# A change to a kernel

A Trainium2 kernel in raw Bass. Each change is traced through the code before it is run; then its result is given, and at the end why.

## The inputs

From the reference program:

~~~python
kernel_name = 'mk_xattn_seq_d1_seqx_r4_30b351'
~~~

The reference program's inputs, by name, type and shape:

~~~text
x: float32 [128, 128, 320]
ctx_2048: float32 [128, 128, 512]
L0_xattn_to_q_w: float32 [320, 320]
L0_xattn_to_k_w: float32 [512, 320]
L0_xattn_to_v_w: float32 [512, 320]
L0_xattn_to_k_object_w: float32 [512, 320]
L0_xattn_to_v_object_w: float32 [512, 320]
L0_xattn_to_k_others_w: float32 [512, 320]
L0_xattn_to_v_others_w: float32 [512, 320]
L0_xattn_to_k_ip_w: float32 [512, 320]
L0_xattn_to_v_ip_w: float32 [512, 320]
L0_xattn_to_out_w: float32 [320, 320]
L0_xattn_to_out_b: float32 [320]
~~~

## The kernel

This version passes the check below. Parts that the changes do not touch are left out, as marked.

~~~python
import concourse.bass as bass
from concourse import mybir
from contextlib import ExitStack
B, S, T = 128, 128, 128
C, CA = 320, 512
H = 20
D = C // H
SEGS = [(0, 77), (77, 81), (81, 85), (85, 128)]
NSEG = len(SEGS)
SCALE = 1.0 / float(D) ** 0.5
P = 128
NB = 4
G = B // NB
RG = 32
NRG = P // RG
UH = 16
UNITS = [(0, 0), (1, 0), (2, None), (0, 1), (1, 1)]
NU = len(UNITS)
PT_OF = [0, 1, 2, 0, 1]
QH = 4
NCH = UH // QH
VW = 2 * D
CK = CA // P
CX = 3
MKV = 2 * C // P
MK = 3
CT = C - 2 * P
SMALL = [1, 2]
LARGE = [0, 3]
W0 = SEGS[0][1] + SEGS[0][1] % 2
SA, SE = SEGS[SMALL[0]][0], SEGS[SMALL[-1]][1]
NSM = SE - SA
N_SMALL = len(SMALL) * MKV
N_CONSTS = 2
N_PADS = 3
FIRST = [("q", 0), ("q", 1), ("q", 2), ("kv", 0), ("kv", 1), ("kv", 2)]
SEQ = [("kv", 3), ("kv", 4), ("q", 0), ("v", 0), ("v", 1), ("q", 1), ("kv", 0), ("q", 2), ("kv", 1), ("v", 2),
       ("v", 3), ("kv", 2)]
LAST = [job for job in SEQ if job not in FIRST]
BANKS = [("kv", 3), ("kv", 4), ("y", 0), ("q", 0), ("v", 0), ("y", 1), ("v", 1), ("q", 1), ("kv", 0), ("y", 2), ("q", 2),
         ("kv", 1), ("y", 3), ("v", 2), ("v", 3), ("kv", 2)]
RING = [("tr", 0, 0), ("tr", 0, 1), ("tr", 0, 2), ("tr", 0, 3),
# ... lines 43 to 46 left out
LAST_SLOTS = 5
def live(i, n):
    return not isinstance(i, int) or 0 <= i < n
def job_count(g, job):
    body = g - 1 if job in FIRST else g
    if isinstance(body, int) and body == -1:
        return FIRST.index(job) + 1
    order = LAST if isinstance(body, int) and body == G - 1 else SEQ
    return body * len(SEQ) + len(FIRST) + order.index(job) + 1
def bank_of(g, job):
    if isinstance(g, int) and g == 0 and job in FIRST:
        return FIRST.index(job) % 2
    return BANKS.index(job) % 2
def unit_of(g, n):
    return (g + n // NU, n % NU) if n >= 0 else (g - 1, n + NU)
def place_of(s, h):
    m, j, ab = h // 8, h % 8 // 2, h % 2
    if m < 2:
        return PT_OF[m + 3 * (s // 2)], 4 * j + 2 * (s % 2) + ab
    return PT_OF[2], 4 * (j + 2 * (s // 2)) + 2 * (s % 2) + ab
def xattn_kernel(nc: bass.Bass, x, xT, cT, cT_small, wq, wk, wv, wko, wvo, wkt, wvt, wki, wvi, wo, bo, out):
    fp32 = mybir.dt.float32
    fp32r = mybir.dt.float32r
    ALU = mybir.AluOpType
    ACT = mybir.ActivationFunctionType
    AX = mybir.AxisListType
    small_scr = nc.dram_tensor("small_scratch", [G, P, MKV * NB * NSM], fp32, kind="Internal").ap()
    with ExitStack() as stack:
        def sb(name, shape, dt=fp32):
            return stack.enter_context(nc.sbuf_tensor(name, shape, dt))
        def banks(name, n=1):
            return stack.enter_context(nc.psum_tensor(name, [P, n * 512], fp32))
        def sem(name):
            return stack.enter_context(nc.semaphore(name))
        x_raw = sb("x_raw", [P, CX, NB * S])
        x_hi = sb("x_hi", [P, CX, NB * S], fp32r)
        x_lo = sb("x_lo", [P, CX, NB * S], fp32r)
        c_in = sb("c_in", [P, CK, NB, T])
        c0 = [sb(f"c0_{i}", [P, CK, NB, W0], fp32r) for i in range(2)]
        x_res = sb("x_res", [P, 2, C])
        vT = sb("vT", [P, 3, NB, T])
        w_q2 = sb("w_q2", [P, 3, CT])
        w3 = sb("w3", [P, CK, 2 * C])
        w0 = [sb(f"w0_{i}", [P, CK, 2 * C], fp32r) for i in range(2)]
        w_q = [sb(f"w_q{i}", [P, 3, 2 * P], fp32r) for i in range(2)]
        w_o = [sb(f"w_o{i}", [P, 3, C], fp32r) for i in range(2)]
        small = sb("small", [P, MKV, NB, NSM])
        c_few = sb("c_few", [P, CK - 1, NB * B])
        ident = sb("ident", [P, P])
        ident_r = sb("ident_r", [P, P], fp32r)
        parity = sb("parity", [P, 2])
        q_T = [sb("q_T0", [P, NB * S]), sb("q_T1", [P, NB * S]), sb("q_T2", [P, NB // 2 * S])]
        k_T = [sb("k_T0", [P, 2, NB, T]), sb("k_T1", [P, 2, NB, T]), sb("k_T2", [P, 2, NB // 2, T])]
        m_seg = sb("m_seg", [P, UH, NSEG])
# ... lines 101 to 117 left out
        small_all = pT[:, :, :].rearrange("p h s -> p (h s)")[:, 0:G * MKV * NB * NSM]\
# ... lines 119 to 127 left out
        job_ps = [banks(f"job_ps{i}") for i in range(2)]
# ... lines 129 to 136 left out
        consts_made = sem("consts_made")
# ... lines 138 to 140 left out
        parity_made = sem("parity_made")
        v_pad_cleared = sem("v_pad_cleared")
        x_loaded = sem("x_loaded")
        c_loaded = sem("c_loaded")
# ... lines 145 to 153 left out
        small_freed = sem("small_freed")
        small_stored = sem("small_stored")
        small_rest_stored = sem("small_rest_stored")
        small_loaded = sem("small_loaded")
        job_filled = sem("job_filled")
        job_emptied = sem("job_emptied")
        k2_made = sem("k2_made")
        moved = [sem(f"moved{i}") for i in range(2)]
        res_loaded = [sem(f"res_loaded{i}") for i in range(2)]
        s_filled = sem("s_filled")
        max_reduced = sem("max_reduced")
# ... lines 165 to 181 left out
        def after(eng, s, value):
            if not isinstance(value, int) or value > 0:
                eng.wait_ge(s, value)
        def groups(eng, slot, begun=0):
            def body(g, at=0):
                for n in range(at, NU):
                    slot(g, n)
            body(0, begun)
            with eng.Fori(1, G - 3) as g:
                body(g)
            for g in range(G - 3, G):
                body(g)
            for n in range(LAST_SLOTS):
                slot(G, n)
        seg_w = [(wk, wv), (wko, wvo), (wkt, wvt), (wki, wvi)]
        N_W_Q = 3
        W_FIRST = [(wq_raw[:, 0:2, 0:2 * P], w_q[0][:, 0:2, :]), (wq_raw[P - CT:P, 2, 0:2 * P], w_q[0][P - CT:P, 2, :]),
                   (wq_raw[0:CT, 2, 0:2 * P], w_q[1][0:CT, 2, :])]
        W_SECOND = [(wq_raw[:, 0:2, 0:2 * P], w_q[0][:, 0:2, :], w_q[1][:, 0:2, :]),
                    (wq_raw[0:CT, 2, 0:2 * P], w_q[1][0:CT, 2, :], w_q[0][0:CT, 2, :])]
        @block.sync
        def _(sp):
            def load_c(g):
                if not (isinstance(g, int) and g == 0):
                    sp.wait_ge(job_filled, job_count(g - 1, ("kv", MKV - 1)))
                sp.dma_start(c_in[:, :, :, :].rearrange("p k b t -> p k (b t)"), cT[g]).then_inc(c_loaded, 16)
            def load_small(g):
                if isinstance(g, int) and g == 1:
                    sp.wait_ge(small_stored, 16)
                elif isinstance(g, int) and g == 2:
                    sp.wait_ge(small_rest_stored, 16)
                sp.dma_start(small[:, :, :, :].rearrange("p m b t -> p (m b t)"), small_scr[g]).then_inc(small_loaded, 16)
            def load_x(g):
                if not (isinstance(g, int) and g == 0):
                    sp.wait_ge(job_filled, job_count(g - 1, ("q", 2)))
                sp.dma_start(x_raw[:, :, :], xT[g]).then_inc(x_loaded, 16)
            def load_res(b, i):
                sp.dma_start(x_res[:, i, :], x[b]).then_inc(res_loaded[i], 16)
            def finish(g, s):
                b = g * NB + s
                if live(b, B):
                    sp.wait_ge(y_made, b + 1)
                    sp.dma_start(out[b], y[:, s % 2, :]).then_inc(y_stored[s % 2], 16)
                    if live(b + 2, B):
                        load_res(b + 2, s % 2)
            def move(g, u, half):
                n = g * NU + u
                at = half * UH // 2
                if half == 0:
                    sp.wait_ge(scaled, n + 1)
                after(sp, tr_filled, NCH * (n - 1) + NCH // 2 * (half + 1))
                sp.dma_start(probs_r[:, at:at + UH // 2, :].bitcast(fp32), probs[:, u * UH + at:u * UH + at + UH // 2, :])\
                  .then_inc(moved[half], 16)
            def load_w(dst, s, which, loaded):
                sp.dma_start(dst[:, :, which * C:(which + 1) * C],
                             seg_w[s][which].rearrange("(k p) c -> p k c", p=P)).then_inc(loaded, 16)
# ... lines 238 to 257 left out
            sp.dma_start(wo_raw[:, 0:2, :], wo[0:2 * P, :].rearrange("(k p) c -> p k c", p=P)).then_inc(w_o_loaded, 16)
            sp.dma_start(wo_raw[0:CT, 2, :], wo[2 * P:C, :]).then_inc(w_o_loaded, 16)
            sp.wait_ge(pads_made, N_PADS)
            sp.dma_start(wo_raw[CT:CT + 1, 2, :], bo.rearrange("(a c) -> a c", a=1)).then_inc(w_o_loaded, 16)
            move(0, 0, 0)
            move(0, 0, 1)
            sp.wait_ge(small_freed, N_SMALL)
            for i in range(2):
                load_res(i, i)
            sp.dma_start(small_scr[1], small_all[:, 1, :, :, :].rearrange("p m b t -> p (m b t)")).then_inc(small_stored, 16)
            sp.dma_start(small_scr[2:G].rearrange("g p n -> p g n"),
                         small_all[:, 2:G, :, :, :].rearrange("p g m b t -> p g (m b t)")).then_inc(small_rest_stored, 16)
            def body(g):
                if not (isinstance(g, int) and g == 0):
                    move(g - 1, 4, 0)
                    move(g - 1, 4, 1)
                if live(g + 1, G):
                    load_c(g + 1)
                    load_small(g + 1)
                if not (isinstance(g, int) and g == 0):
                    move(g, 0, 0)
                    move(g, 0, 1)
                finish(g - 1, 0)
                move(g, 1, 0)
                move(g, 1, 1)
                finish(g - 1, 1)
                move(g, 2, 0)
                move(g, 2, 1)
                finish(g - 1, 2)
                if live(g + 2, G):
                    load_x(g + 2)
                move(g, 3, 0)
                finish(g - 1, 3)
                move(g, 3, 1)
# ... lines 292 to 303 left out
        def _(pool):
            pool.memset(ident[:, :], 0.0).then_inc(consts_made, 1)
            pool.memset(vT[0:P - CT, 0, :, :], 0.0).then_inc(consts_made, 1)
            pool.wait_ge(consts_made, N_CONSTS)
            pool.affine_select(out=ident[:, :], in_=ident[:, :], compare_op=ALU.not_equal, fill=1.0, base=0,
                               pattern=[[-1, P]], channel_multiplier=1).then_inc(ident_made, 1)
            def c_low(g, i):
                pool.wait_ge(c_hi_made, (g - 1) * 2 + i + 1)
                a = 2 * i
                pool.tensor_tensor(c0[1][:, a:a + 2, :, :].rearrange("p k b t -> p (k b) t"),
                                   c_in[:, a:a + 2, :, 0:W0].rearrange("p k b t -> p (k b) t"),
                                   c0[0][:, a:a + 2, :, :].bitcast(fp32).rearrange("p k b t -> p (k b) t"), ALU.subtract)\
                    .then_inc(c_lo_made, 1)
            def x_low(g, k):
                pool.wait_ge(x_hi_made, (g - 1) * CX + k + 1)
                pool.tensor_tensor(x_lo[:, k, :], x_raw[:, k, :], x_hi[:, k, :].bitcast(fp32), ALU.subtract)\
                    .then_inc(x_lo_made, 1)
            def scale(g, u):
                n = g * NU + u
                pool.wait_ge(rl_made, n + 1)
                pr = probs[:, u * UH:(u + 1) * UH, :]
                r = rl[:, u, :, :]
                for s in LARGE:
                    a, e = SEGS[s]
                    pool.tensor_tensor(pr[:, :, a:e], pr[:, :, a:e], r[:, :, s:s + 1].broadcast_to((P, UH, e - a)), ALU.mult)
                v = pr[:, :, SA:SE].rearrange("p h (a t) -> p h a t", a=len(SMALL))
                rs = r[:, :, SMALL[0]:SMALL[-1] + 1].rearrange("p h (a t) -> p h a t", t=1)
                pool.tensor_tensor(v, v, rs.broadcast_to((P, UH, len(SMALL), NSM // len(SMALL))), ALU.mult)\
                    .then_inc(scaled, 1)
            def oT_low(g, s):
                b = g * NB + s
                pool.wait_ge(oT_hi_made, b + 1)
                pool.tensor_tensor(oT[1][:, s % 2, :, :], oT_raw[:, s % 2, :, :], oT[0][:, s % 2, :, :].bitcast(fp32),
                                   ALU.subtract).then_inc(oT_lo_made, 1)
            for n, (raw, first, second) in enumerate(W_SECOND):
                pool.wait_ge(w_hi_made, len(W_FIRST))
                after(pool, w_lo_made, n)
                pool.tensor_tensor(second, raw, first.bitcast(fp32), ALU.subtract).then_inc(w_lo_made, 1)
            for k in range(CX):
                x_low(1, k)
            for m in range(MKV):
                pool.wait_ge(w0_hi_made, m + 1)
                pool.tensor_tensor(w0[1][:, :, m * P:(m + 1) * P], w0_raw[:, :, m * P:(m + 1) * P],
                                   w0[0][:, :, m * P:(m + 1) * P].bitcast(fp32), ALU.subtract).then_inc(w0_lo_made, 1)
            pool.wait_ge(wo_hi_made, 1)
            pool.tensor_tensor(w_o[1][:, :, :], wo_raw[:, :, :], w_o[0][:, :, :].bitcast(fp32), ALU.subtract)\
                .then_inc(wo_lo_made, 1)
            def slot(g, n):
                if isinstance(g, int) and (g, n) == (0, 1):
                    pool.wait_ge(job_filled, job_count(0, ("kv", MKV - 1)))
                    pool.wait_ge(w0_lo_made, MKV)
                    pool.memset(v_flat, 0.0).then_inc(v_pad_cleared, 1)
                if n == 2 and live(g + 1, G):
                    c_low(g + 1, 1)
                if n in (0, 2) and live(g - 1, G):
                    oT_low(g - 1, n)
                if n == 0 and live(g - 1, G):
                    oT_low(g - 1, 1)
                if live(g, G):
                    scale(g, n)
                if n == 0:
                    if live(g + 1, G) and not (isinstance(g, int) and g == 0):
                        x_low(g + 1, 1)
                        x_low(g + 1, 2)
                if n == 1 and live(g + 1, G):
                    c_low(g + 1, 0)
                if n == 2 and live(g - 1, G):
                    oT_low(g - 1, 3)
                if n == 4 and live(g + 2, G):
                    x_low(g + 2, 0)
            groups(pool, slot)
        @block.scalar
        def _(act):
            def evacuate(g, job):
                kind, i = job
                ps = job_ps[bank_of(g, job)]
                tokens = ps[:, :].rearrange("p (b t) -> p b t", b=NB)
                act.wait_ge(job_filled, job_count(g, job))
                if kind == "v":
                    if isinstance(g, int) and (g, i) == (0, 0):
# ... lines 384 to 386 left out
                    act.activation(dst[:, :, 0:4:3, :], ps[:, P - CT:3 * P].rearrange("p (a e d) -> p a e d", e=2, d=D),
                                   ACT.Copy).then_inc(job_emptied, 1)
                elif kind == "q":
                    after(act, s_filled, (g - 1) * NU + (4, 5, 3)[i])
                    act.activation(q_T[i][:, :], ps[:, 0:(NB * S, NB * S, NB // 2 * S)[i]], ACT.Copy).then_inc(job_emptied, 1)
                elif i < 2:
                    after(act, s_filled, (g - 1) * NU + (4, 5)[i])
                    act.activation(k_T[i][:, 0, :, :], tokens, ACT.Copy, scale=parity[:, 0:1])
                    act.activation(k_T[i][:, 1, :, :], tokens, ACT.Copy, scale=parity[:, 1:2]).then_inc(job_emptied, 1)
                else:
                    act.activation(vT[:, i - 2, :, :], tokens, ACT.Copy).then_inc(job_emptied, 1)
            def evacuate_third(g, a):
                job = ("kv", 2)
                tokens = job_ps[bank_of(g, job)][:, :].rearrange("p (b t) -> p b t", b=NB)
                if a == 0:
                    act.wait_ge(job_filled, job_count(g, job))
                    after(act, s_filled, (g - 1) * NU + 3)
                for half in range(2):
                    at = half * CT
                    last = act.activation(k_T[2][at:at + CT, a, :, :], tokens[0:CT, 2 * half:2 * half + 2, :], ACT.Copy,
                                          scale=parity[0:CT, a:a + 1])
                last.then_inc(k2_made, 1)
            def evacuate_values(g):
                ps = job_ps[bank_of(g, ("kv", 2))]
                act.activation(vT[CT:P, 0, :, :], ps[CT:P, :].rearrange("p (b t) -> p b t", b=NB), ACT.Copy)\
                   .then_inc(job_emptied, 1)
            def c_high(g, i):
                act.wait_ge(c_loaded, (g + 1) * 16)
                act.activation(c0[0][:, 2 * i:2 * i + 2, :, :], c_in[:, 2 * i:2 * i + 2, :, 0:W0], ACT.Copy).then_inc(c_hi_made, 1)
            def x_high(g, k):
                if k == 0:
                    act.wait_ge(x_loaded, (g + 1) * 16)
                    if not (isinstance(g, int) and g == 1):
                        act.wait_ge(job_filled, job_count(g - 1, ("q", 1)))
                act.activation(x_hi[:, k, :], x_raw[:, k, :], ACT.Copy).then_inc(x_hi_made, 1)
            def exponent(g, u):
                act.wait_ge(shifted, g * NU + u + 1)
                pr = probs[:, u * UH:(u + 1) * UH, :]
                act.activation(pr, pr, ACT.Exp, scale=SCALE).then_inc(exp_done, 1)
            def copy_pT(g, n, q):
                gg, u = unit_of(g, n - 1)
                if not live(gg, G):
                    return
                act.wait_ge(tr_filled, NCH * (gg * NU + u) + q + 1)
                if q == 0:
                    if isinstance(gg, int) and (gg, u) == (0, 0):
                        act.wait_ge(small_stored, 16)
                        act.wait_ge(small_rest_stored, 16)
                    after(act, pv_filled, gg * NB + (0 if u < 3 else 2))
                h = PT_OF[u] * UH + q * QH
                ring = ring_ps[RING.index(("tr", n, q)) % 2]
                act.activation(pT[:, h:h + QH, :], ring[:, :].rearrange("p (h s) -> p h s", h=QH), ACT.Copy)\
# ... lines 439 to 452 left out
            def oT_high(g, s):
                b = g * NB + s
                act.wait_ge(oT_copied, b + 1)
                after(act, y_filled, b - 1)
                act.activation(oT[0][:, s % 2, :, :], oT_raw[:, s % 2, :, :], ACT.Copy).then_inc(oT_hi_made, 1)
# ... lines 458 to 562 left out
            def reduce_max(g, u):
                dve.wait_ge(s_filled, g * NU + u + 1)
                for k in LARGE:
                    a, e = SEGS[k]
                    dve.tensor_reduce(m_seg[:, :, k:k + 1], s_heads[:, :, a:e], axis=AX.X, op=ALU.max).then_inc(max_reduced, 1)
                dve.tensor_reduce(m_seg[:, :, SMALL[0]:SMALL[-1] + 1],
                                  s_heads[:, :, SA:SE].rearrange("p h (a t) -> p h a t", a=len(SMALL)),
                                  axis=AX.X, op=ALU.max).then_inc(max_reduced, 1)
# ... lines 571 to 585 left out
            def sum_up(g, u):
                n = g * NU + u
                pr = probs[:, u * UH:(u + 1) * UH, :]
                dve.wait_ge(exp_done, n + 1)
                after(dve, rl_made, n)
                for s in LARGE:
                    a, e = SEGS[s]
                    dve.tensor_reduce(l_seg[:, :, s:s + 1], pr[:, :, a:e], axis=AX.X, op=ALU.add)
                dve.tensor_reduce(l_seg[:, :, SMALL[0]:SMALL[-1] + 1],
                                  pr[:, :, SA:SE].rearrange("p h (a t) -> p h a t", a=len(SMALL)),
                                  axis=AX.X, op=ALU.add).then_inc(l_made, 1)
            def invert(g, u):
                n = g * NU + u
                dve.wait_ge(l_made, n + 1)
                after(dve, scaled, n - NU + 1)
                dve.reciprocal(rl[:, u, :, :], l_seg[:, :, :]).then_inc(rl_made, 1)
            def add_residual(g, s):
                b = g * NB + s
                ps = job_ps[bank_of(g, ("y", s))]
                dve.wait_ge(y_filled, b + 1)
                dve.wait_ge(res_loaded[s % 2], (g * (NB // 2) + s // 2 + 1) * 16)
                if isinstance(g, int) and g == 0 and s < 2:
                    dve.wait_ge(wo_lo_made, 1)
                after(dve, y_stored[s % 2], (g * (NB // 2) + s // 2) * 16)
                dve.tensor_tensor(y[:, s % 2, :], ps[:, 0:C], x_res[:, s % 2, :], ALU.add).then_inc(y_made, 1)
# ... lines 611 to 619 left out
            def copy_small(m):
                for i in range(len(SMALL)):
                    n = len(SMALL) * m + i
                    dve.wait_ge(small_filled, n + 1)
                    k = SEGS[SMALL[i]][0] - SA
                    dve.tensor_copy(small_all[:, :, m, :, k:k + NB].rearrange("p g b t -> p t g b"),
                                    ring_ps[n % 2][:, :].rearrange("p (t g b) -> p t g b", t=NB, g=G)).then_inc(small_freed, 1)
            def slot(g, n):
                nxt, u = unit_of(g, n + 1)
                if live(nxt, G):
                    reduce_max(nxt, u)
                    shift(nxt, u)
                if live(g, G):
                    sum_up(g, n)
                    invert(g, n)
                if n > 0 and live(g - 1, G):
                    add_residual(g - 1, n - 1)
# ... lines 637 to 649 left out
        def _(pe):
            def small_jobs(m):
                pe.wait_ge(c_few_loaded, 16 * 4)
                pe.wait_ge(w_few_loaded[0], 16 * len(SMALL))
                if m >= 2:
                    pe.wait_ge(w_few_loaded[1], 16 * len(SMALL))
                for i in range(len(SMALL)):
                    n = len(SMALL) * m + i
                    after(pe, small_freed, n - 1)
                    for k in range(CK):
                        few = (c_few[:, k, :] if k < CK - 1 else few_last) if i == 0 else few_a[:, k, :] if k < 2 else few_b[:, k - 2, :]
                        last = pe.matmul(ring_ps[n % 2][:, :], w_small[:, i, k, m * P:(m + 1) * P], few,
                                         start=(k == 0), stop=(k == CK - 1))
                    last.then_inc(small_filled, 1)
            def wait_bank(body, job):
                if isinstance(body, int) and body == -1:
                    after(pe, job_emptied, FIRST.index(job) - 1)
                    return
                at = BANKS.index(job)
                while True:
                    at -= 2
                    if at < 0:
                        at, body = at + len(BANKS), body - 1
                    kind, i = BANKS[at]
                    if isinstance(body, int) and body == -1:
                        pe.wait_ge(job_emptied, len(FIRST) - 1 + at % 2)
                        return
                    if kind == "y":
                        if live(body - 1, G):
                            pe.wait_ge(y_made, (body - 1) * NB + i + 1)
                            return
                    else:
                        group = body + 1 if BANKS[at] in FIRST else body
                        if live(group, G):
                            pe.wait_ge(job_emptied, job_count(group, BANKS[at]))
                            return
            def context_last(g, i):
                job = ("kv", i)
                wait_bank(g - 1 if job in FIRST else g, job)
                dst = job_ps[bank_of(g, job)][:, :].rearrange("p (b t) -> p b t", b=NB)
                if i == 0:
                    pe.wait_ge(c_loaded, (g + 1) * 16)
                if isinstance(g, int) and g == 0:
                    pe.wait_ge(w_kv_loaded[0], 16 * 2)
                    if i >= 2:
                        pe.wait_ge(w_kv_loaded[1], 16 * 2)
                a, e = SEGS[3]
                for k in range(CK):
                    pe.matmul(dst[:, :, a:e], w3[:, k, i * P:(i + 1) * P], c_in[:, k, :, a:e], start=(k == 0),
                              stop=(k == CK - 1))
            def context_first(g, i):
                job = ("kv", i)
                dst = job_ps[bank_of(g, job)][:, :].rearrange("p (b t) -> p b t", b=NB)
                m = slice(i * P, (i + 1) * P)
                if isinstance(g, int) and g == 0:
                    a, e = SEGS[0]
                    for k in range(CK):
                        pe.matmul(dst[:, :, a:e], w0_raw[:, k, m], c_in[:, k, :, a:e], start=(k == 0), stop=(k == CK - 1))
                    pe.wait_ge(small_freed, len(SMALL) * (i + 1))
                    few = small_all[:, 0, i, :, :]
                else:
                    if i == 0:
                        pe.wait_ge(c_lo_made, g * 2)
                        if isinstance(g, int) and g == 1:
                            pe.wait_ge(w0_lo_made, MKV)
                        pe.wait_ge(small_loaded, g * 16)
                    for k in range(CK):
                        for a, c in ((0, 0), (0, 1), (1, 0)):
                            pe.matmul(dst[:, :, 0:W0], w0[a][:, k, m], c0[c][:, k, :, :],
                                      start=(k == 0 and (a, c) == (0, 0)), stop=(k == CK - 1 and (a, c) == (1, 0)))
                    few = small[:, i, :, :]
                pe.matmul(dst[:, :, SA:SE], ident[:, :], few, start=True, stop=True).then_inc(job_filled, 1)
            def query(g, i):
                job = ("q", i)
                wait_bank(g - 1, job)
                ps = job_ps[bank_of(g, job)]
                if i == 2:
                    if isinstance(g, int) and g == 0:
                        pe.wait_ge(w_q2_loaded, 16 * 2)
                        pe.wait_ge(w_q2_padded, 1)
                    w = NB * S // 2
                    for k in range(3):
                        for half in range(2):
                            last = pe.matmul(ps[half * CT:(half + 1) * CT, 0:w], w_q2[:, k, :],
                                             x_raw[:, k, half * w:(half + 1) * w], start=(k == 0), stop=(k == 2))
                elif isinstance(g, int) and g == 0:
                    for k in range(3):
                        rows = P if k < 2 else CT
                        last = pe.matmul(ps[:, :], wq_raw[0:rows, k, i * P:(i + 1) * P], x_raw[0:rows, k, :],
                                         start=(k == 0), stop=(k == 2))
                else:
                    if i == 0:
                        if isinstance(g, int) and g == 1:
                            pe.wait_ge(w_lo_made, len(W_SECOND))
                        pe.wait_ge(x_lo_made, g * CX)
                    for k in range(2):
                        for a, c in ((0, 0), (0, 1), (1, 0)):
                            pe.matmul(ps[:, :], w_q[a][:, k, i * P:(i + 1) * P], (x_hi, x_lo)[c][:, k, :],
                                      start=(k == 0 and (a, c) == (0, 0)), stop=False)
                    for c in range(2):
                        last = pe.matmul(ps[:, :], w_q[0][:, 2, i * P:(i + 1) * P], (x_hi, x_lo)[c][:, 2, :],
                                         start=False, stop=(c == 1))
                last.then_inc(job_filled, 1)
            def turn_values(g, i):
                job = ("v", i)
                wait_bank(g, job)
                ps = job_ps[bank_of(g, job)]
                if i == 0:
                    pe.wait_ge(job_emptied, job_count(g, ("kv", MKV - 1)))
                for k in range(3):
                    last = pe.transpose(ps[:, k * P:(k + 1) * P], vT[:, k, i, :], ident[:, :])
                last.then_inc(job_filled, 1)
            def scores(g, u):
                m, pair = UNITS[u]
                if u < 2:
                    pe.wait_ge(job_emptied, job_count(g, ("kv", m)))
                elif u == 2:
                    pe.wait_ge(k2_made, 2 * g + 2)
                after(pe, shifted, g * NU + u)
                for s in range(2):
                    b = s if pair is None else 2 * pair + s
                    for j in range(NRG):
                        rows = slice(j * RG, (j + 1) * RG)
                        last = pe.matmul(s_rows[:, j, s, :, :], q_T[m][rows, b * S:(b + 1) * S], k_T[m][rows, :, b, :],
                                         start=True, stop=True)
                last.then_inc(s_filled, 1)
            def wait_ring(g, at):
                while True:
                    at -= 2
# ... lines 779 to 792 left out
            def transpose_p(g, n, q):
                gg, u = unit_of(g, n - 1)
                if not live(gg, G):
                    return
                at = RING.index(("tr", n, q))
                wait_ring(g, at)
                pe.wait_ge(moved[q // 2], (gg * NU + u + 1) * 16)
                for k in range(QH):
                    last = pe.transpose(ring_ps[at % 2][:, k * S:(k + 1) * S].bitcast(fp32r), probs_r[:, q * QH + k, :],
                                        ident_r[:, :])
                last.then_inc(tr_filled, 1)
# ... lines 804 to 819 left out
            def project(g, s):
                if not live(g - 1, G):
                    return
                wait_bank(g, ("y", s))
                ps = job_ps[bank_of(g, ("y", s))]
                if isinstance(g, int) and (g, s) == (1, 0):
                    pe.wait_ge(wo_lo_made, 1)
                pe.wait_ge(oT_lo_made, (g - 1) * NB + s + 1)
                for k in range(3):
                    for a, c in ((0, 0), (0, 1), (1, 0)):
                        last = pe.matmul(ps[:, 0:C], oT[a][:, s % 2, k, :], w_o[c][:, k, :],
                                         start=(k == 0 and (a, c) == (0, 0)), stop=(k == 2 and (a, c) == (1, 0)))
                last.then_inc(y_filled, 1)
            pe.wait_ge(w_q_loaded, 16 * N_W_Q)
            pe.wait_ge(x_loaded, 16)
            for i in range(3):
                query(0, i)
            pe.wait_ge(ident_made, 1)
            pe.wait_ge(ident_r_made, 1)
            small_jobs(0)
            context_last(0, 0)
            context_first(0, 0)
            scores(0, 0)
            small_jobs(1)
            context_last(0, 1)
            context_first(0, 1)
            scores(0, 1)
            small_jobs(2)
            context_last(0, 2)
            context_first(0, 2)
            small_jobs(3)
            small_jobs(4)
            context_last(0, 3)
            def slot(g, n):
                nxt, u = unit_of(g, n + 2)
                if live(nxt, G):
                    scores(nxt, u)
                if n == 0:
                    if live(g, G):
                        context_first(g, 3)
                    transpose_p(g, n, 0)
                    if live(g, G):
                        context_last(g, 4)
                    transpose_p(g, n, 1)
                    if live(g, G):
                        context_first(g, 4)
                    transpose_p(g, n, 2)
                    project(g, 0)
                    transpose_p(g, n, 3)
# ... lines 869 to 882 left out
                if n == 2:
                    if live(g + 1, G):
                        query(g + 1, 1)
                    transpose_p(g, n, 0)
                    if live(g + 1, G):
                        context_last(g + 1, 0)
                    transpose_p(g, n, 1)
                    if live(g + 1, G):
                        context_first(g + 1, 0)
                    transpose_p(g, n, 2)
                    project(g, 2)
                    transpose_p(g, n, 3)
                if n == 3:
                    if live(g + 1, G):
                        query(g + 1, 2)
                        context_last(g + 1, 1)
                    transpose_p(g, n, 0)
                    if live(g + 1, G):
                        context_first(g + 1, 1)
                    transpose_p(g, n, 1)
                    project(g, 3)
                    transpose_p(g, n, 2)
# ... lines 905 to 907 left out
                if n == 4:
                    values(g, n, 0)
                    values(g, n, 1)
                    if live(g, G):
                        turn_values(g, 3)
                    if live(g + 1, G):
                        context_last(g + 1, 2)
                    transpose_p(g, n, 0)
                    if live(g + 1, G):
                        context_first(g + 1, 2)
                    transpose_p(g, n, 1)
                    if live(g + 1, G):
                        context_last(g + 1, 3)
                    transpose_p(g, n, 2)
                    transpose_p(g, n, 3)
            groups(pe, slot)
_X = "L0_xattn_"
_INS = ["x", "xT", "cT", "cT_small"] + [_X + n for n in (
    "to_q_w", "to_k_w", "to_v_w", "to_k_object_w", "to_v_object_w", "to_k_others_w", "to_v_others_w",
    "to_k_ip_w", "to_v_ip_w", "to_out_w", "to_out_b")]
def kernel(**inputs):
# ... lines 929 to 933 left out
    ctx = _np.asarray(inputs["ctx_2048"])
    by_channel = x.reshape(G, NB * S, C).transpose(0, 2, 1)
    xT = _np.concatenate([by_channel, by_channel[:, 2 * P:C]], axis=1)
    laid_out = dict(inputs)
    laid_out["xT"] = xT.reshape(G, CX, P, NB * S).transpose(0, 2, 1, 3)
    laid_out["cT"] = ctx.reshape(G, NB * T, CK, P).transpose(0, 3, 2, 1)
    laid_out["cT_small"] = ctx[:, SA:SE].reshape(B, len(SMALL), NB, CK, P).transpose(1, 4, 3, 2, 0)\
        .reshape(len(SMALL), P, CK, NB * B)
    nc = _bacc.Bacc("TRN2", target_bir_lowering=False, num_devices=1)
    arrays, args = {}, []
    for name in _INS:
        a = _np.ascontiguousarray(laid_out[name])
        arrays[f"in_{name}"] = a
        args.append(nc.dram_tensor(f"in_{name}", a.shape, _mybir.dt.from_np(a.dtype), kind="ExternalInput").ap())
    args.append(nc.dram_tensor("out_0", (B, S, C), _mybir.dt.float32, kind="ExternalOutput").ap())
# ... lines 949 to 952 left out
~~~

## The check

Each version is built for the chip and then run in the instruction-level simulator with its race detector on. The run must end, and the outputs must be finite and agree with the reference within bounds. A version can fail by a data race, a semaphore race, a deadlock, NaN or inf, wrong values, a read of memory that it has not written, or a refusal by the build. The simulator fills memory that was never written with NaN and refuses most reads of bytes that still belong to an earlier tile.

## Change 1, to the kernel above

~~~diff
--- before.py
+++ after.py
@@ -5,7 +5,9 @@
 C, CA = 320, 512
 H = 20
 D = C // H
-SEGS = [(0, 77), (77, 81), (81, 85), (85, 128)]
+SEGS = [(0, 77), (120, 124), (124, 128), (77, 120)]
+TOKENS = list(range(0, 77)) + list(range(85, 128))
+FEW = list(range(77, 85))
 NSEG = len(SEGS)
 SCALE = 1.0 / float(D) ** 0.5
 P = 128
@@ -81,7 +83,7 @@
         x_raw = sb("x_raw", [P, CX, NB * S])
         x_hi = sb("x_hi", [P, CX, NB * S], fp32r)
         x_lo = sb("x_lo", [P, CX, NB * S], fp32r)
-        c_in = sb("c_in", [P, CK, NB, T])
+        c_in = sb("c_in", [P, CK, NB, SA])
         c0 = [sb(f"c0_{i}", [P, CK, NB, W0], fp32r) for i in range(2)]
         x_res = sb("x_res", [P, 2, C])
         vT = sb("vT", [P, 3, NB, T])
@@ -158,6 +160,7 @@
         job_filled = sem("job_filled")
         job_emptied = sem("job_emptied")
         k2_made = sem("k2_made")
+        few_placed = sem("few_placed")
         moved = [sem(f"moved{i}") for i in range(2)]
         res_loaded = [sem(f"res_loaded{i}") for i in range(2)]
         s_filled = sem("s_filled")
@@ -210,6 +213,8 @@
                     sp.wait_ge(small_stored, 16)
                 elif isinstance(g, int) and g == 2:
                     sp.wait_ge(small_rest_stored, 16)
+                if not (isinstance(g, int) and g == 1):
+                    sp.wait_ge(few_placed, (MK + 1) * (g - 1) + MK + 1)
                 sp.dma_start(small[:, :, :, :].rearrange("p m b t -> p (m b t)"), small_scr[g]).then_inc(small_loaded, 16)
             def load_x(g):
                 if not (isinstance(g, int) and g == 0):
@@ -335,13 +340,46 @@
                 pool.wait_ge(oT_hi_made, b + 1)
                 pool.tensor_tensor(oT[1][:, s % 2, :, :], oT_raw[:, s % 2, :, :], oT[0][:, s % 2, :, :].bitcast(fp32),
                                    ALU.subtract).then_inc(oT_lo_made, 1)
+            def few_source(g, m):
+                if isinstance(g, int) and g == 0:
+                    pool.wait_ge(small_freed, len(SMALL) * (m + 1))
+                    return small_all[:, 0, :, :, :]
+                pool.wait_ge(small_loaded, g * 16)
+                return small[:, :, :, :]
+            heads_of = parity[:, :].rearrange("p (a o) -> p a o", o=1)
+            def place_keys(g, m):
+                few = few_source(g, m)
+                after(pool, s_filled, (g - 1) * NU + (4, 5, 3)[m])
+                for a in range(2):
+                    if m < 2:
+                        last = pool.tensor_tensor(k_T[m][:, a, :, SA:SE], few[:, m, :, :],
+                                                  heads_of[:, a:a + 1, :].broadcast_to((P, NB, NSM)), ALU.mult)
+                    else:
+                        for half in range(2):
+                            last = pool.tensor_tensor(k_T[2][half * CT:(half + 1) * CT, a, :, SA:SE],
+                                                      few[0:CT, 2, 2 * half:2 * half + 2, :],
+                                                      heads_of[0:CT, a:a + 1, :].broadcast_to((CT, 2, NSM)), ALU.mult)
+                last.then_inc(few_placed, 1)
+            def place_values(g):
+                few = few_source(g, MKV - 1)
+                if not (isinstance(g, int) and g == 0):
+                    pool.wait_ge(job_filled, job_count(g - 1, ("v", NB - 1)))
+                pool.tensor_tensor(vT[CT:P, 0, :, SA:SE], few[CT:P, 2, :, :], few[CT:P, 2, :, :], ALU.max)
+                for m in range(MK, MKV):
+                    last = pool.tensor_tensor(vT[:, m - 2, :, SA:SE], few[:, m, :, :], few[:, m, :, :], ALU.max)
+                last.then_inc(few_placed, 1)
             for n, (raw, first, second) in enumerate(W_SECOND):
                 pool.wait_ge(w_hi_made, len(W_FIRST))
                 after(pool, w_lo_made, n)
                 pool.tensor_tensor(second, raw, first.bitcast(fp32), ALU.subtract).then_inc(w_lo_made, 1)
+            pool.wait_ge(parity_made, 2)
+            place_keys(0, 0)
             for k in range(CX):
                 x_low(1, k)
+            place_keys(0, 1)
             for m in range(MKV):
+                if m == 1:
+                    place_keys(0, 2)
                 pool.wait_ge(w0_hi_made, m + 1)
                 pool.tensor_tensor(w0[1][:, :, m * P:(m + 1) * P], w0_raw[:, :, m * P:(m + 1) * P],
                                    w0[0][:, :, m * P:(m + 1) * P].bitcast(fp32), ALU.subtract).then_inc(w0_lo_made, 1)
@@ -359,18 +397,26 @@
                     oT_low(g - 1, n)
                 if n == 0 and live(g - 1, G):
                     oT_low(g - 1, 1)
+                if n == 3 and live(g + 1, G):
+                    place_keys(g + 1, 1)
                 if live(g, G):
                     scale(g, n)
+                if isinstance(g, int) and (g, n) == (0, 0):
+                    place_values(0)
                 if n == 0:
                     if live(g + 1, G) and not (isinstance(g, int) and g == 0):
                         x_low(g + 1, 1)
                         x_low(g + 1, 2)
                 if n == 1 and live(g + 1, G):
+                    place_keys(g + 1, 0)
+                    place_keys(g + 1, 2)
                     c_low(g + 1, 0)
                 if n == 2 and live(g - 1, G):
                     oT_low(g - 1, 3)
                 if n == 4 and live(g + 2, G):
                     x_low(g + 2, 0)
+                if n == 4 and live(g + 1, G):
+                    place_values(g + 1)
             groups(pool, slot)
         @block.scalar
         def _(act):
@@ -391,10 +437,11 @@
                     act.activation(q_T[i][:, :], ps[:, 0:(NB * S, NB * S, NB // 2 * S)[i]], ACT.Copy).then_inc(job_emptied, 1)
                 elif i < 2:
                     after(act, s_filled, (g - 1) * NU + (4, 5)[i])
-                    act.activation(k_T[i][:, 0, :, :], tokens, ACT.Copy, scale=parity[:, 0:1])
-                    act.activation(k_T[i][:, 1, :, :], tokens, ACT.Copy, scale=parity[:, 1:2]).then_inc(job_emptied, 1)
+                    act.activation(k_T[i][:, 0, :, 0:SA], tokens[:, :, 0:SA], ACT.Copy, scale=parity[:, 0:1])
+                    act.activation(k_T[i][:, 1, :, 0:SA], tokens[:, :, 0:SA], ACT.Copy, scale=parity[:, 1:2])\
+                       .then_inc(job_emptied, 1)
                 else:
-                    act.activation(vT[:, i - 2, :, :], tokens, ACT.Copy).then_inc(job_emptied, 1)
+                    act.activation(vT[:, i - 2, :, 0:SA], tokens[:, :, 0:SA], ACT.Copy).then_inc(job_emptied, 1)
             def evacuate_third(g, a):
                 job = ("kv", 2)
                 tokens = job_ps[bank_of(g, job)][:, :].rearrange("p (b t) -> p b t", b=NB)
@@ -403,12 +450,12 @@
                     after(act, s_filled, (g - 1) * NU + 3)
                 for half in range(2):
                     at = half * CT
-                    last = act.activation(k_T[2][at:at + CT, a, :, :], tokens[0:CT, 2 * half:2 * half + 2, :], ACT.Copy,
+                    last = act.activation(k_T[2][at:at + CT, a, :, 0:SA], tokens[0:CT, 2 * half:2 * half + 2, 0:SA], ACT.Copy,
                                           scale=parity[0:CT, a:a + 1])
                 last.then_inc(k2_made, 1)
             def evacuate_values(g):
                 ps = job_ps[bank_of(g, ("kv", 2))]
-                act.activation(vT[CT:P, 0, :, :], ps[CT:P, :].rearrange("p (b t) -> p b t", b=NB), ACT.Copy)\
+                act.activation(vT[CT:P, 0, :, 0:SA], ps[CT:P, :].rearrange("p (b t) -> p b t", b=NB)[:, :, 0:SA], ACT.Copy)\
                    .then_inc(job_emptied, 1)
             def c_high(g, i):
                 act.wait_ge(c_loaded, (g + 1) * 16)
@@ -432,6 +479,7 @@
                     if isinstance(gg, int) and (gg, u) == (0, 0):
                         act.wait_ge(small_stored, 16)
                         act.wait_ge(small_rest_stored, 16)
+                        act.wait_ge(few_placed, MK + 1)
                     after(act, pv_filled, gg * NB + (0 if u < 3 else 2))
                 h = PT_OF[u] * UH + q * QH
                 ring = ring_ps[RING.index(("tr", n, q)) % 2]
@@ -683,42 +731,38 @@
                         if live(group, G):
                             pe.wait_ge(job_emptied, job_count(group, BANKS[at]))
                             return
-            def context_last(g, i):
+            def context_first(g, i):
                 job = ("kv", i)
                 wait_bank(g - 1 if job in FIRST else g, job)
                 dst = job_ps[bank_of(g, job)][:, :].rearrange("p (b t) -> p b t", b=NB)
-                if i == 0:
-                    pe.wait_ge(c_loaded, (g + 1) * 16)
+                m = slice(i * P, (i + 1) * P)
                 if isinstance(g, int) and g == 0:
+                    pe.wait_ge(c_loaded, 16)
                     pe.wait_ge(w_kv_loaded[0], 16 * 2)
                     if i >= 2:
                         pe.wait_ge(w_kv_loaded[1], 16 * 2)
-                a, e = SEGS[3]
-                for k in range(CK):
-                    pe.matmul(dst[:, :, a:e], w3[:, k, i * P:(i + 1) * P], c_in[:, k, :, a:e], start=(k == 0),
-                              stop=(k == CK - 1))
-            def context_first(g, i):
-                job = ("kv", i)
-                dst = job_ps[bank_of(g, job)][:, :].rearrange("p (b t) -> p b t", b=NB)
-                m = slice(i * P, (i + 1) * P)
-                if isinstance(g, int) and g == 0:
                     a, e = SEGS[0]
                     for k in range(CK):
                         pe.matmul(dst[:, :, a:e], w0_raw[:, k, m], c_in[:, k, :, a:e], start=(k == 0), stop=(k == CK - 1))
-                    pe.wait_ge(small_freed, len(SMALL) * (i + 1))
-                    few = small_all[:, 0, i, :, :]
                 else:
                     if i == 0:
                         pe.wait_ge(c_lo_made, g * 2)
                         if isinstance(g, int) and g == 1:
                             pe.wait_ge(w0_lo_made, MKV)
-                        pe.wait_ge(small_loaded, g * 16)
                     for k in range(CK):
                         for a, c in ((0, 0), (0, 1), (1, 0)):
                             pe.matmul(dst[:, :, 0:W0], w0[a][:, k, m], c0[c][:, k, :, :],
                                       start=(k == 0 and (a, c) == (0, 0)), stop=(k == CK - 1 and (a, c) == (1, 0)))
-                    few = small[:, i, :, :]
-                pe.matmul(dst[:, :, SA:SE], ident[:, :], few, start=True, stop=True).then_inc(job_filled, 1)
+            def context_last(g, i):
+                job = ("kv", i)
+                dst = job_ps[bank_of(g, job)][:, :].rearrange("p (b t) -> p b t", b=NB)
+                a, e = SEGS[3]
+                if i == 0:
+                    pe.wait_ge(c_loaded, (g + 1) * 16)
+                for k in range(CK):
+                    last = pe.matmul(dst[:, :, a:e], w3[:, k, i * P:(i + 1) * P], c_in[:, k, :, a:e], start=(k == 0),
+                                     stop=(k == CK - 1))
+                last.then_inc(job_filled, 1)
             def query(g, i):
                 job = ("q", i)
                 wait_bank(g - 1, job)
@@ -756,6 +800,7 @@
                 ps = job_ps[bank_of(g, job)]
                 if i == 0:
                     pe.wait_ge(job_emptied, job_count(g, ("kv", MKV - 1)))
+                    pe.wait_ge(few_placed, (MK + 1) * g + MK + 1)
                 for k in range(3):
                     last = pe.transpose(ps[:, k * P:(k + 1) * P], vT[:, k, i, :], ident[:, :])
                 last.then_inc(job_filled, 1)
@@ -765,6 +810,8 @@
                     pe.wait_ge(job_emptied, job_count(g, ("kv", m)))
                 elif u == 2:
                     pe.wait_ge(k2_made, 2 * g + 2)
+                if u < 3:
+                    pe.wait_ge(few_placed, (MK + 1) * g + m + 1)
                 after(pe, shifted, g * NU + u)
                 for s in range(2):
                     b = s if pair is None else 2 * pair + s
@@ -837,32 +884,32 @@
             pe.wait_ge(ident_made, 1)
             pe.wait_ge(ident_r_made, 1)
             small_jobs(0)
+            context_first(0, 0)
             context_last(0, 0)
-            context_first(0, 0)
             scores(0, 0)
             small_jobs(1)
+            context_first(0, 1)
             context_last(0, 1)
-            context_first(0, 1)
             scores(0, 1)
             small_jobs(2)
+            context_first(0, 2)
             context_last(0, 2)
-            context_first(0, 2)
             small_jobs(3)
             small_jobs(4)
-            context_last(0, 3)
+            context_first(0, 3)
             def slot(g, n):
                 nxt, u = unit_of(g, n + 2)
                 if live(nxt, G):
                     scores(nxt, u)
                 if n == 0:
                     if live(g, G):
-                        context_first(g, 3)
+                        context_last(g, 3)
                     transpose_p(g, n, 0)
                     if live(g, G):
+                        context_first(g, 4)
+                    transpose_p(g, n, 1)
+                    if live(g, G):
                         context_last(g, 4)
-                    transpose_p(g, n, 1)
-                    if live(g, G):
-                        context_first(g, 4)
                     transpose_p(g, n, 2)
                     project(g, 0)
                     transpose_p(g, n, 3)
@@ -885,20 +932,20 @@
                         query(g + 1, 1)
                     transpose_p(g, n, 0)
                     if live(g + 1, G):
+                        context_first(g + 1, 0)
+                    transpose_p(g, n, 1)
+                    if live(g + 1, G):
                         context_last(g + 1, 0)
-                    transpose_p(g, n, 1)
-                    if live(g + 1, G):
-                        context_first(g + 1, 0)
                     transpose_p(g, n, 2)
                     project(g, 2)
                     transpose_p(g, n, 3)
                 if n == 3:
                     if live(g + 1, G):
                         query(g + 1, 2)
+                        context_first(g + 1, 1)
+                    transpose_p(g, n, 0)
+                    if live(g + 1, G):
                         context_last(g + 1, 1)
-                    transpose_p(g, n, 0)
-                    if live(g + 1, G):
-                        context_first(g + 1, 1)
                     transpose_p(g, n, 1)
                     project(g, 3)
                     transpose_p(g, n, 2)
@@ -911,13 +958,13 @@
                     if live(g, G):
                         turn_values(g, 3)
                     if live(g + 1, G):
+                        context_first(g + 1, 2)
+                    transpose_p(g, n, 0)
+                    if live(g + 1, G):
                         context_last(g + 1, 2)
-                    transpose_p(g, n, 0)
-                    if live(g + 1, G):
-                        context_first(g + 1, 2)
                     transpose_p(g, n, 1)
                     if live(g + 1, G):
-                        context_last(g + 1, 3)
+                        context_first(g + 1, 3)
                     transpose_p(g, n, 2)
                     transpose_p(g, n, 3)
             groups(pe, slot)
@@ -936,8 +983,8 @@
     xT = _np.concatenate([by_channel, by_channel[:, 2 * P:C]], axis=1)
     laid_out = dict(inputs)
     laid_out["xT"] = xT.reshape(G, CX, P, NB * S).transpose(0, 2, 1, 3)
-    laid_out["cT"] = ctx.reshape(G, NB * T, CK, P).transpose(0, 3, 2, 1)
-    laid_out["cT_small"] = ctx[:, SA:SE].reshape(B, len(SMALL), NB, CK, P).transpose(1, 4, 3, 2, 0)\
+    laid_out["cT"] = ctx[:, TOKENS].reshape(G, NB * SA, CK, P).transpose(0, 3, 2, 1)
+    laid_out["cT_small"] = ctx[:, FEW].reshape(B, len(SMALL), NB, CK, P).transpose(1, 4, 3, 2, 0)\
         .reshape(len(SMALL), P, CK, NB * B)
     nc = _bacc.Bacc("TRN2", target_bir_lowering=False, num_devices=1)
     arrays, args = {}, []
~~~

### Trace

1. The diff, hunk by hunk.
 - SEGS: order in memory becomes 0:77, 120:124, 124:128, 77:120. TOKENS and FEW are new. SA=120, SE=128, NSM=8, W0=78.
 - c_in narrows to [P, 4, 4, 120].
 - New semaphore `few_placed`.
 - `load_small`: waits `few_placed` before refilling `small`.
 - Pool: new `few_source`, `place_keys`, `place_values`, which write columns 120:128 of k_T and vT.
 - Pool prologue: `place_keys(0, 0)`, `(0, 1)`, `(0, 2)`.
 - Pool slots: `place_keys(g + 1, 0)` and `(g + 1, 2)` at n=1, `(g + 1, 1)` at n=3, `place_values(g + 1)` at n=4, `place_values(0)` at (0,0).
 - ACT evacuations narrow to columns 0:120.
 - `copy_pT` (0,0): waits `few_placed` 4.
 - PE: `context_first` now precedes `context_last`; the identity matmul is gone; `job_filled` is incremented by `context_last`.
 - `turn_values` and `scores` wait `few_placed`.
 - PE prologue and slots: the two context calls swap places.
 - Host: `cT` and `cT_small` are gathered by TOKENS and FEW.

2. Layout. c_in holds 77 + 43 = 120 tokens, and `NB * SA` = 480 matches `ctx[:, TOKENS]`. FEW gives 8 tokens, reshaped to 2×4. `copy_small` uses offsets SEGS[1][0]-120=0 and SEGS[2][0]-120=4. Keys and values are permuted alike, and the weights index s is unchanged, so the sum over tokens is the same. Values agree.

3. Does column 77, computed with segment 0's weights because W0=78, survive? `context_first` writes 0:78 with start, then `context_last` writes 77:120 with `start=(k == 0)`. The PSUM page of the Trainium skill says such a matmul clears the bits of the bank and overwrites what it addresses; columns 0:77 keep their data. The first group of matmuls is finished by then, because matmuls run in program order on that engine. Column 77 ends right.

4. Waits that went with removed blocks. `wait_bank`, `w_kv_loaded` and group 0's `c_loaded` moved to `context_first`, which now comes first. The `small_freed` and `small_loaded` waits moved to Pool's `few_source`. `job_filled` is now raised after the last read of c_in for each job, so `load_c(g + 1)` waiting on ("kv", 4) covers w0, w3, c0 and c_in readers. Increment order stays q, kv as in SEQ: n=2 q1, kv0; n=3 q2, kv1, v2; n=4 v3, kv2; next n=0 kv3, kv4.

5. Buffer reuse. For g=2, `load_small` needs `few_placed` 4·1+4=8, which is all four placements of group 1. `small_all` lies over pT; `copy_pT` waits for 4, all placements of group 0. vT columns: `place_values(g)` waits for `job_filled` of (g-1, v3), the last transpose of those bytes. These hold.

6. Operands on Pool. `heads_of[:, a:a + 1, :]` is [P,1,1], broadcast to [P,4,8], matching few[:, m] and the k_T slice. For m=2, half=1 the output starts at partition 64 while both inputs start at 0; both inputs share a start. For `tensor_tensor` on GpSimd the Trainium skill does not say that such an output offset is refused. All operands are SBUF, so the PSUM prohibition is not touched. `parity_made` reaching 2 rests on left-out lines.

7. Prologue deadlock? `scores(0, 0)` needs `few_placed` 1; Pool reaches it after W_SECOND and `small_freed` 2, from `copy_small(0)` following `small_jobs(0)`. `scores(0, 1)` needs 2, after x_low(1,·), whose x_raw load needs only `job_filled` 3. The places of x_high, w_hi and w0_hi in ACT are left out. The printed lines show no cycle.

8. Does each value of `few_placed` name the placement that its reader wants? Group 0: Pool issues keys 0, 1, 2, then values, giving 1, 2, 3, 4. `scores(0, u)` waits 1, 2, 3 for m=0, 1, 2. Matches.

9. Group 1, run by hand. Pool slot (0,1): `place_keys(1, 0)` makes 5, then `place_keys(1, 2)` makes 6. Pool slot (0,3): `place_keys(1, 1)` makes 7. Slot (0,4): `place_values(1)` makes 8.
 The reader: `pe.wait_ge(few_placed, (MK + 1) * g + m + 1)`.
 - scores(1,0): 5, met by keys 0. Right.
 - scores(1,1): 4+1+1=6, met by keys **2**. Keys 1 brings 7.
 - scores(1,2): 7, all three keys. Right.
 So `scores(1, 1)` reads `k_T[1][rows, :, b, :]`, all 128 columns, with a wait that does not cover the write of columns 120:128.

10. Does another chain order Pool's `place_keys(1, 1)` before `scores(1, 1)`? That scores call opens PE slot (0,4), since unit_of(0, 6) = (1,1).
 - `job_emptied` of ("kv", 1): ACT wrote columns 0:120 only; the printed ACT code for that job does not wait on Pool's placement.
 - `shifted` ≥ 6: shift(1,0) on DVE, in slot (0,4), after `invert(0, 3)`, which waits `scaled` n-4, nothing for n=3. The body of shift is left out.
 - PE's earlier `transpose_p(0, 3, q)` waits `moved` of unit 2, hence `scaled` 3, which is Pool slot 2, before the placement in slot 3.
 - `project(g, 3)` in later groups needs oT_low(g-1,3), at the end of Pool slot 2, again before it.
 - `query` and context need x_lo and c_lo from slots before 3.
 None reaches Pool slot 3. The placement itself waits only `s_filled` 5, so it may run late or early.

11. Middle trip g=10: scores(10,1) waits 42; keys (10,0) and (10,2) make 41 and 42, keys (10,1) makes 43. The last group, 31, behaves the same: wait 126, needed 127.

12. Is it rather a semaphore race? All increments of `few_placed` come from Pool's single queue, and the thresholds are reached in one sequence. The fault is an unordered write and read of SBUF bytes, first met at group 1, unit 1. A schedule where Pool finishes early gives right values, yet the pair remains unordered for the detector. Stale keys would be finite values from group 0, so no NaN precedes it. The forecast is a data race on k_T[1] columns 120:128.

Verdict before the run: it fails with a data race (chance of passing: 4 in 100).

### Result

The version was refused by the build.

~~~text
AssertionError: tensor_tensor on nc.gpsimd: max with in0 dt.float32, in1 dt.float32 and out dt.float32 has no Pool-engine datapath: with a floating-point out the Pool engine runs only pow, or add, subtract and mult on floating-point inputs (neuron-cc: NCC_IBIR766 "the Pool engine only supports pow/add/subtract/mult for float TensorTensor", or NCC_IXCG966 / NCC_IXCG083 when in0 is a 32- or 64-bit integer); use nc.vector.tensor_tensor
  line 192, in groups: body(0, begun)
  line 191, in body: slot(g, n)
  line 405, in slot: place_values(0)
  line 367, in place_values: pool.tensor_tensor(vT[CT:P, 0, :, SA:SE], few[CT:P, 2, :, :], few[CT:P, 2, :, :], ALU.max)
~~~

## Trying a fix

The message refuses an `ALU.max` `tensor_tensor` on Pool: with a float out, that engine runs only pow, add, subtract and mult. The change's `place_values` uses max of `few` with itself as a copy; `place_values(0)` meets it first, and the loop over `range(MK, MKV)` repeats it. A repair must supply a float copy on Pool, keeping the `few_placed` increments there; `pool.tensor_copy` is one, with a single input. The refusal hid the fault of steps 9 to 11: from group 1 on, Pool places keys 0, 2, 1, so `scores(1, 1)` waits for 6, which keys 2 supply, while keys 1 bring 7. Moving keys 2 behind keys 1 in slot 3 makes the order 0, 1, 2, as in group 0, and needs no special case in the reader.

~~~diff
--- before.py
+++ after.py
@@ -365,7 +365,7 @@
                 if not (isinstance(g, int) and g == 0):
                     pool.wait_ge(job_filled, job_count(g - 1, ("v", NB - 1)))
-                pool.tensor_tensor(vT[CT:P, 0, :, SA:SE], few[CT:P, 2, :, :], few[CT:P, 2, :, :], ALU.max)
+                pool.tensor_copy(vT[CT:P, 0, :, SA:SE], few[CT:P, 2, :, :])
                 for m in range(MK, MKV):
-                    last = pool.tensor_tensor(vT[:, m - 2, :, SA:SE], few[:, m, :, :], few[:, m, :, :], ALU.max)
+                    last = pool.tensor_copy(vT[:, m - 2, :, SA:SE], few[:, m, :, :])
                 last.then_inc(few_placed, 1)
             for n, (raw, first, second) in enumerate(W_SECOND):
@@ -400,4 +400,5 @@
                 if n == 3 and live(g + 1, G):
                     place_keys(g + 1, 1)
+                    place_keys(g + 1, 2)
                 if live(g, G):
                     scale(g, n)
@@ -410,5 +411,4 @@
                 if n == 1 and live(g + 1, G):
                     place_keys(g + 1, 0)
-                    place_keys(g + 1, 2)
                     c_low(g + 1, 0)
                 if n == 2 and live(g - 1, G):
~~~

Both max operations become copies of the same fp32 values, and 4g+1, 4g+2, 4g+3 now name keys 0, 1, 2 in every group. Keys 2 come later, but `scores(g + 1, 2)` opens PE slot (g+1, 0), and Pool slot (g, 3) needs only `s_filled` values raised by PE slot (g, 2), so no cycle appears. The total per group stays four. The remaining risk lies in the left-out evacuation schedule and in faults the early refusal hid. Chance of passing: 80 in 100.

The patched version failed with a data race.

~~~text
RaceCondition: Serialization hazard (Pool instruction with Q7 core 4 writing SBUF partitions 64-79 then Pool instruction with Q7 core 0 writing SBUF partitions 64-79): the earlier instruction is Pool instruction #18 and engine Pool is only synchronized with Pool instructions through #17 when the current instruction issues; two Q7 cores both reading, or both writing, the same 16 SBUF partitions at the same time can corrupt data and hang the Pool engine (seen on trn2 hardware). Make the Pool engine wait for the earlier instruction's completion before it issues the current one.
Earlier instruction:
I-433 :  PL TensorTensor wait:S[w0_hi_made]>=1 out=[dt.float32r@w0_1_set:[[2560, 128], [640, 4], [1, 128]]] in=[dt.float32@v_pad_set:[[2560, 128], [640, 4], [1, 128]], dt.float32@w0_0_set:[[2560, 128], [640, 4], [1, 128]]] op=AluOpType.subtract  update:S[w0_lo_made]++1
Current instruction:
[cut]
~~~

### A second try, on top of the first

The max refusal is gone, and a fault it hid shows. The current instruction is cut. The earlier one subtracts into `w0` over 128 partitions, where core 4 serves 64-79. `place_keys(0, 2)` follows; its output `k_T[2][half * CT:(half + 1) * CT, ...]` with half=1 starts at partition 64, so core 0 writes 64-79. Pool waits on `small_freed` there, not on `w0_lo_made`. `place_values` makes the same slip at `vT[CT:P, 0, ...]`. Waits would be needed before and after every such instruction. Moving only these two pieces to ACT, beside `evacuate_third` and `evacuate_values`, leaves every printed Pool operand starting at 0. ACT must wait for `small_freed` or `small_loaded`; `k2_made` and `job_emptied` then cover readers, and `job_filled` of ("kv", 4), awaited by `load_c`, covers the refill of `small`.

~~~diff
--- before.py
+++ after.py
@@ -356,8 +356,6 @@
                                                   heads_of[:, a:a + 1, :].broadcast_to((P, NB, NSM)), ALU.mult)
                     else:
-                        for half in range(2):
-                            last = pool.tensor_tensor(k_T[2][half * CT:(half + 1) * CT, a, :, SA:SE],
-                                                      few[0:CT, 2, 2 * half:2 * half + 2, :],
-                                                      heads_of[0:CT, a:a + 1, :].broadcast_to((CT, 2, NSM)), ALU.mult)
+                        last = pool.tensor_tensor(k_T[2][0:CT, a, :, SA:SE], few[0:CT, 2, 0:2, :],
+                                                  heads_of[0:CT, a:a + 1, :].broadcast_to((CT, 2, NSM)), ALU.mult)
                 last.then_inc(few_placed, 1)
             def place_values(g):
@@ -365,5 +363,4 @@
                 if not (isinstance(g, int) and g == 0):
                     pool.wait_ge(job_filled, job_count(g - 1, ("v", NB - 1)))
-                pool.tensor_copy(vT[CT:P, 0, :, SA:SE], few[CT:P, 2, :, :])
                 for m in range(MK, MKV):
                     last = pool.tensor_copy(vT[:, m - 2, :, SA:SE], few[:, m, :, :])
@@ -443,4 +440,6 @@
                 else:
                     act.activation(vT[:, i - 2, :, 0:SA], tokens[:, :, 0:SA], ACT.Copy).then_inc(job_emptied, 1)
+            def few_of(g):
+                return small_all[:, 0, :, :, :] if isinstance(g, int) and g == 0 else small[:, :, :, :]
             def evacuate_third(g, a):
                 job = ("kv", 2)
@@ -449,6 +448,13 @@
                     act.wait_ge(job_filled, job_count(g, job))
                     after(act, s_filled, (g - 1) * NU + 3)
+                    if isinstance(g, int) and g == 0:
+                        act.wait_ge(small_freed, len(SMALL) * MK)
+                    else:
+                        act.wait_ge(small_loaded, g * 16)
                 for half in range(2):
                     at = half * CT
+                    if half == 1:
+                        act.activation(k_T[2][at:at + CT, a, :, SA:SE], few_of(g)[0:CT, 2, 2:4, :], ACT.Copy,
+                                       scale=parity[0:CT, a:a + 1])
                     last = act.activation(k_T[2][at:at + CT, a, :, 0:SA], tokens[0:CT, 2 * half:2 * half + 2, 0:SA], ACT.Copy,
                                           scale=parity[0:CT, a:a + 1])
@@ -456,4 +462,5 @@
             def evacuate_values(g):
                 ps = job_ps[bank_of(g, ("kv", 2))]
+                act.activation(vT[CT:P, 0, :, SA:SE], few_of(g)[CT:P, 2, :, :], ACT.Copy)
                 act.activation(vT[CT:P, 0, :, 0:SA], ps[CT:P, :].rearrange("p (b t) -> p b t", b=NB)[:, :, 0:SA], ACT.Copy)\
                    .then_inc(job_emptied, 1)
~~~

No printed Pool operand now starts at partition 64, so each core keeps its own 16 partitions. The new ACT waits ask for what `context_first` required before `job_filled` of ("kv", 2) in the starting kernel, so a new cycle is unlikely. The bank wait for ("kv", 4) orders the refill of `small` after the ACT reads, and `tr_filled` orders `copy_pT` likewise. The left-out ACT call order and other hidden faults remain the risk. Chance of passing: 80 in 100.

The patched version passed the check.

The run confirms that the copies build and that no Pool hazard is reported; the patched version was not run on a chip. The patch cures the faults, though no run tested the reordered keys alone. "Waits would be needed before and after every such instruction" is too wide: for this hazard a wait is needed only between it and an unfinished Pool instruction, adjacent or not, in which another core makes the same kind of access, read or write, to those partitions, and only where nothing already orders the two. That the cut instruction belongs to `place_keys(0, 2)` follows from the queue order. The first try's "A repair must supply a float copy on Pool" is too strict: the message itself names `nc.vector.tensor_tensor`, and the last patch copies one piece on ACT. Its claim that Pool slot (g, 3) needs only `s_filled` values is too narrow: the placements there also ask for `small_loaded`, which `place_keys(g + 1, 0)` has already awaited, and `scale` waits for `rl_made`. `evacuate_values` has no wait of its own, so its cover rests on the left-out ACT call order. Pool gives up two pieces to ACT; further Pool waits were another cure.

## Why change 1 failed

The build's rule decides the first refusal: an operator has to exist on the engine it is issued on. Before the change, the tokens reached `vT` through the identity matmul and an ACT copy, so Pool copied nothing there.

The second fault has its own rule. A Pool instruction's Q7 cores are counted from the start partition of the operand, so an output that starts at 64 is served from core 0, while a full-height one has core 4 on those partitions. The GPSIMD page of the Trainium skill says that consecutive Pool instructions are no barrier between cores. By the message, two cores that both read or both write the same 16 partitions in different Pool instructions need a wait for the earlier one's completion between them, even where the bytes differ. The printed Pool `tensor_tensor` operands all started at partition 0 before the change.

On a chip. The build refuses this version, so no program exists and nothing reaches a chip.

The trace in hindsight. Step 6 went wrong twice. It checked `place_keys` for broadcast shapes, start partitions and memory, but never asked whether Pool has `ALU.max` for fp32 in `place_values`; step 5 looked at that function only for buffer reuse. The code showed a hint: every other printed Pool `tensor_tensor` uses `ALU.subtract` or `ALU.mult`. Step 6 also noticed the output at partition 64 and asked only whether such an offset is refused, not which core then writes there beside an unfinished instruction.

The count in steps 9 to 11 recomputes correctly, but that race was never run: the build stopped first, and the first try already moved `place_keys(g + 1, 2)` behind `place_keys(g + 1, 1)`. Step 10 says that the placement waits only `s_filled` 5; `few_source` also waits for `small_loaded` 16, which `place_keys(1, 0)` has already waited for on the same queue, so the finding stands. Step 12 ranked a fault of the run without clearing the build, and it placed the first fault at group 1, unit 1, while the Pool hazard of `place_keys(0, 2)` comes earlier, in the prologue.

To carry over. When a change adds compute instructions on Pool, check the ALU operator of each `tensor_tensor` against the four that the message allows for a floating-point output, and the start partition of every operand against the Pool instructions still unfinished, before tracing any other order of events.
